# A change to a kernel

A Trainium2 kernel in raw Bass. Each change is traced through the code before it is run; then its result is given, and at the end why.

## The inputs

From the reference program:

~~~python
kernel_name = 'mk_flamingo_gated_d4_seqx_r8_f1e2d4'
~~~

The reference program's inputs, by name, type and shape:

~~~text
x: float32 [8, 128, 256]
ctx_2048: float32 [8, 128, 256]
mask_BxS2_ff1: float32 [8, 128]
g_xattn: float32 [4]
g_ffn: float32 [4]
L0_xattn_wq: float32 [256, 256]
L0_xattn_bq: float32 [256]
L0_xattn_wkv: float32 [512, 256]
L0_xattn_bkv: float32 [512]
L0_xattn_wp: float32 [256, 256]
L0_xattn_bp: float32 [256]
L0_ffn_W_router: float32 [256, 8]
L0_ffn_W_gate: float32 [256, 688]
L0_ffn_W_up: float32 [256, 688]
L0_ffn_W_down: float32 [688, 256]
L0_ffn_sA_gate: float32 [256, 8]
L0_ffn_sB_gate: float32 [8, 688]
L0_ffn_sA_up: float32 [256, 8]
L0_ffn_sB_up: float32 [8, 688]
L0_ffn_sA_down: float32 [688, 8]
L0_ffn_sB_down: float32 [8, 256]
L0_ffn_A_gate: float32 [8, 256, 8]
L0_ffn_B_gate: float32 [8, 8, 688]
L0_ffn_A_up: float32 [8, 256, 8]
L0_ffn_B_up: float32 [8, 8, 688]
L0_ffn_A_down: float32 [8, 688, 8]
L0_ffn_B_down: float32 [8, 8, 256]
L0_ffn_expert_bias: float32 [8]
L1_xattn_Wq: float32 [256, 256]
L1_xattn_bq: float32 [256]
L1_xattn_Wkv: float32 [256, 512]
L1_xattn_bkv: float32 [512]
L1_xattn_Wp: float32 [256, 256]
L1_xattn_bp: float32 [256]
L1_ffn_w1: float32 [704, 256]
L1_ffn_w2: float32 [704, 256]
L1_ffn_w3: float32 [256, 704]
L2_ffn_gate_w: float32 [16, 256]
L2_ffn_w_gate: float32 [16, 256, 176]
L2_ffn_w_up: float32 [16, 256, 176]
L2_ffn_w_down: float32 [16, 176, 256]
L2_ffn_ws_gate: float32 [256, 352]
L2_ffn_ws_up: float32 [256, 352]
L2_ffn_ws_down: float32 [352, 256]
L3_xattn_Wq: float32 [256, 256]
L3_xattn_bq: float32 [256]
L3_xattn_Wk: float32 [256, 256]
L3_xattn_bk: float32 [256]
L3_xattn_Wv: float32 [256, 256]
L3_xattn_bv: float32 [256]
L3_xattn_Wqf: float32 [64, 16]
L3_xattn_Wkf: float32 [64, 16]
L3_xattn_Wo: float32 [256, 256]
L3_xattn_bo: float32 [256]
L3_ffn_weight: float32 [256, 256]
L3_ffn_scale: float32 [256]
L3_ffn_expert_masks: float32 [32, 256, 256]
L3_ffn_router_w: float32 [32, 256]
~~~

## The kernel

This version passes the check below. Parts that the changes do not touch are left out, as marked.

~~~python
from contextlib import ExitStack
import concourse.bass as bass
from concourse import mybir
ALU = mybir.AluOpType
ACT = mybir.ActivationFunctionType
AX = mybir.AxisListType
F32 = mybir.dt.float32
BF16 = mybir.dt.bfloat16
FP16 = mybir.dt.float16
I32 = mybir.dt.int32
P = 128
NB = 8
S = 128
D = 256
DC = D // P
T = NB * S
# ... lines 17 to 22 stand in the diff
Q_MIN = 1e-8
E0, R0, F0 = 8, 8, 688
LR = R0 * (E0 + 1)
F1 = 704
H2, D2 = 8, 16
# ... lines 28 to 35 left out
SPLIT = 3 * HD
def chunks(n):
    return [(a, min(P, n - a)) for a in range(0, n, P)]
class Ring:
    def __init__(self, banks, full, evacuated):
        self.banks, self.full, self.evacuated = banks, full, evacuated
        self.filled = self.taken = 0
    def claim(self, pe, ahead=0):
        n = self.filled + ahead
        if n >= len(self.banks):
            pe.wait_ge(self.evacuated, n - len(self.banks) + 1)
        return self.banks[n % len(self.banks)]
    def fill(self, last_matmul):
        last_matmul.then_inc(self.full, 1)
        self.filled += 1
        return self.filled
    def take(self, eng):
        eng.wait_ge(self.full, self.taken + 1)
        self.taken += 1
        return self.banks[(self.taken - 1) % len(self.banks)]
    def release(self, last_read):
        last_read.then_inc(self.evacuated, 1)
        return self.taken
# ... lines 59 to 68 left out
class Arena:
    def __init__(self, ap):
        self.ap, self.at = ap, 0
    def tile(self, shape, dt=F32):
        n = 1
        for d in shape:
            n *= d
        size = (n * (4 if dt in (F32, I32) else 2) + 3) // 4
        v = self.ap[:, self.at:self.at + size]
        self.at += size
        assert self.at <= self.ap.shape[1], (self.at, self.ap.shape)
        if dt != F32:
            v = v.bitcast(dt)
        if len(shape) > 1:
            names = [f"d{i}" for i in range(len(shape))]
            v = v.rearrange(f"p ({' '.join(names)}) -> p {' '.join(names)}",
                            **{k: d for k, d in zip(names[1:], shape[1:])})
        return v
def bc(ap, shape):
    return ap.to_broadcast(shape)
def build(nc, A, out):
    ctx = ExitStack()
    with ctx:
        sems = {}
        def sig(name):
            if name not in sems:
                sems[name] = ctx.enter_context(nc.semaphore(name))
            return sems[name]
        def sb(name, shape, dt=F32):
            return ctx.enter_context(nc.sbuf_tensor(name, [P] + shape, dt))[...]
# ... lines 99 to 104 stand in the diff
        X = sb("X", [NB, D])
        xn = sb("xn", [NB, D])
# ... lines 107 to 113 stand in the diff
        identf = sb("identf", [P])
        identb = sb("identb", [P], BF16)
        identh = sb("identh", [P], FP16)
        onesf = sb("onesf", [P])
        onesb = sb("onesb", [P], BF16)
        tri = sb("tri", [P], BF16)
        mask8 = sb("mask8", [8])
# ... lines 121 to 125 left out
        pairm = sb("pairm", [2 * HA])
# ... lines 127 to 134 left out
        q8 = sb("q8", [3, NB])
        am = sb("am", [P])
        qs = sb("qs", [P])
        qr = sb("qr", [P])
# ... lines 139 to 151 left out
        arena = sb("arena", [23040])
# ... lines 153 to 155 left out
        a = Arena(weights)
        w_q0, w_kv0, w_p0 = a.tile([DC, D]), a.tile([2 * DC, D]), a.tile([DC, D])
        wqT, wkT, wvT, wpT = [a.tile([DC, D]) for _ in range(4)]
        bq0, bk0 = a.tile([DC]), a.tile([DC])
        a.at = 6144
# ... lines 161 to 172 stand in the diff
        lt12 = a.tile([6 * D])
        sqk, invk = a.tile([NB, D]), a.tile([NB, D])
        a = Arena(weights)
        W1q, W1kv, W1p = a.tile([DC, D]), a.tile([DC, 2 * D]), a.tile([DC, D])
        a.at += 2 * DC
        w1n, w2n = a.tile([6, D]), a.tile([6, D])
        k_stacks = [a.tile([H, 4, HD], BF16)]
        bv2, sv = a.tile([DC]), a.tile([DC])
        a = Arena(arena)
        q_stacks = a.tile([NB, H, 4, HD], BF16)
        qf = a.tile([NB, D])
        a.at = 6208
        KT_odd = a.tile([NB, H // 2, P], BF16)
        k_stacks += [a.tile([H, 4, HD], BF16) for _ in range(3)]
        a.at = 10304
        V1, V1_pairs = a.tile([NB, D], FP16), a.tile([NB // 2, D], FP16)
        size1, inv_wide = a.tile([P]), a.tile([D])
        spare = Arena(vaug.rearrange("p t h d -> p (t h d)"))
        k_stacks += [spare.tile([H, 4, HD], BF16) for _ in range(4)]
        a.at = 12288
        QT, PE1 = a.tile([NB, H // 2, P], BF16), a.tile([2, T])
        a.at = 18928
        KT = [a.tile([NB, H // 2, P], BF16), KT_odd]
        a.at = 18928
        kf = a.tile([NB, D])
        kr = xn
# ... lines 199 to 203 left out
        PT1_late = xn.rearrange("p t d -> p (t d)").bitcast(FP16).rearrange("p (s k q) -> p s k q", k=NB, q=P)
# ... lines 205 to 210 left out
        assert a.at <= 8576
        a.at = 8576
        hparts[1] = a.tile([6, T], FP16)
        p1 = hT[:, 0:2, :].rearrange("p a (b n) -> p (a b) n", n=HALF)
        xparts1 = [hT[:, 2 + i, :].bitcast(FP16).rearrange("p (c n) -> p c n", c=DC) for i in range(2)]
        a = Arena(arena)
        a.at = 8576
# ... lines 218 to 225 left out
        weights_shared = a.at
# ... lines 227 to 244 left out
        kvb = a.tile([NB, 8, 2 * HA])
# ... lines 246 to 252 left out
        def norm_dve(dve, l, add, between=lambda t: None):
            for t in range(NB + 2):
                if t < NB:
                    done = add(t)
# ... lines 257 to 260 left out
                if t < NB:
                    dve.wait_ge(*done)
                    dve.bn_stats(st[:, t, :], X[:, t, :]).then_inc(sig("ln_stats"), 1)
# ... lines 264 to 266 left out
                if t >= 2:
                    k = t - 2
                    dve.wait_ge(sig("ln_rstd"), NB * l + k + 1)
                    dve.tensor_scalar(xn[:, k, :], X[:, k, :], mv[:, k, 0:1], rstd[:, k:k + 1],
                                      ALU.subtract, ALU.mult).then_inc(sig("ln_ready"), 1)
# ... lines 272 to 278 left out
        def keep_clock(pe, unread, times):
            columns = unread.shape[1]
            n = P if columns % P == 0 else columns // 2
            for _ in range(times):
                pe.matmul(unread.rearrange("p (a n) -> p a n", n=n), identh, bc(identh[:, 0:n].unsqueeze(1), [P, columns // n, n]),
                          start=True, stop=True)
        def tokens_T_pe(pe, src, ready, value, waits=(0, 0, 0, 0)):
            for g in range(2):
                half_T_pe(pe, src, ready, value, g, waits if g == 1 else (0, 0, 0, 0))
            return ids["xT", 1]
        def half_T_pe(pe, src, ready, value, g, waits=(0, 0, 0, 0)):
            for c in range(DC):
                bank = ring_a.claim(pe)
                for k in range(4):
                    if c == 0 and waits[k]:
                        keep_clock(pe, ring_a.claim(pe, 1), waits[k])
                    pe.wait_ge(ready, value(4 * g + k))
                    mm = pe.transpose(bank[:, k * P:(k + 1) * P],
                                      src[:, 4 * g + k, c * P:(c + 1) * P], identf)
                ids["xT", g] = ring_a.fill(mm)
        def tokens_logits_pe(pe, l, router, e, ahead, waits=(0, 0, 0, 0), beside=0):
# ... lines 300 to 302 left out
            for t in range(NB):
                if t == ahead:
                    half_T_pe(pe, xn, *ready, 1, waits)
                    keep_clock(pe, ring_a.claim(pe), 2 * beside)
                pe.wait_ge(ring_a.evacuated, ids["xT", t // 4])
# ... lines 308 to 312 left out
        def half_T_act(act, dst, g):
            for c in range(DC):
                bank = ring_a.take(act)
                ring_a.release(act.activation(dst[:, c, g * HALF:(g + 1) * HALF], bank, ACT.Copy))
        def tokens_T_act(act, dst, scale=None):
# ... lines 318 to 325 left out
        def weight_T_pe(pe, w):
            bank = ring_a.claim(pe)
            for c in range(DC):
                for o in range(DC):
                    mm = pe.transpose(bank[:, c * D + o * P:c * D + (o + 1) * P], w[:, o, c * P:(c + 1) * P], identf)
            return ring_a.fill(mm)
        def weight_T_act(act, dst):
            bank = ring_a.take(act)
            src = bank.rearrange("p (c n) -> p c n", c=DC)
            return ring_a.release(act.activation(dst, src, ACT.Copy))
        def qdq_dve(dve, step, tiles, scratch, ready, wait_tile):
            n = len(tiles)
            large, size, inv = (q8[:, i, 0:n] for i in range(3))
            for i, v in enumerate(tiles):
                wait_tile(i)
                step(dve.tensor_reduce(large[:, i:i + 1], v, AX.X, ALU.max, apply_absolute_value=True))
# ... lines 342 to 344 left out
            step(dve.reciprocal(inv, size))
            step.wait()
            first = step.n
            for i, v in enumerate(tiles):
                step(dve.tensor_scalar(scratch[i], v, inv[:, i:i + 1], MAGIC, ALU.mult, ALU.add))
            for i, v in enumerate(tiles):
                step.wait(first + i + 1)
                dve.tensor_scalar(v, scratch[i], MAGIC, size[:, i:i + 1], ALU.subtract, ALU.mult).then_inc(ready, 1)
        def add_bias_pe(pe, bank, bias):
            return pe.matmul(bank[:, 0:D], onesb[0:3, :], bias_parts[0:3, BIASES.index(bias), :], start=False, stop=True)
        def biases_dve(dve, step, i0, i1):
# ... lines 356 to 360 left out
            for i, part in enumerate(parts):
                step(dve.tensor_copy(part, left))
                step.wait()
                if i < 2:
                    step(dve.tensor_tensor(left, left, part, ALU.subtract))
                    step.wait()
            step(dve.tensor_scalar(flat, parts[0], identf[0:3, 0:1], None, ALU.mult))
            for i in (1, 2):
                step.wait()
                r = dve.scalar_tensor_tensor(flat, parts[i], identf[0:3, i:i + 1], flat, ALU.mult, ALU.add)
# ... lines 371 to 373 left out
        def project_pe(pe, w, bias):
            for t in range(NB):
                project_tile_pe(pe, w, bias, t, ring_v)
        def project_tile_pe(pe, w, bias, t, ring):
            bank = ring.claim(pe)
            for c in range(DC):
                pe.matmul(bank[:, 0:D], xT[:, c, t * P:(t + 1) * P], w[:, c, :], start=(c == 0), stop=False)
            ring.fill(add_bias_pe(pe, bank, bias))
        def add_to_x(dve, l, scaled_gate=None, ring=ring_v):
            def add(t):
                bank = ring.take(dve)
                r = dve.scalar_tensor_tensor(X[:, t, :], bank[:, 0:D], gate(l) if scaled_gate is None else scaled_gate,
                                             X[:, t, :], ALU.mult, ALU.add)
# ... lines 387 to 389 left out
        def hidden_pe(pe, wg, wu, cuts, lora=None, first=0, end=None):
            for fc, (f0, fn) in list(enumerate(cuts))[first:end]:
                for g in range(2):
                    for which, w, ring in ((0, wg, ring_a), (1, wu, ring_v)):
                        bank = ring.claim(pe)
                        for c in range(DC):
                            mm = pe.matmul(bank[0:fn, :], w[:, c, f0:f0 + fn], xT[:, c, g * HALF:(g + 1) * HALF],
                                           start=(c == 0), stop=(c == DC - 1 and lora is None))
                        if lora is not None:
                            b, z = lora[which]
                            mm = pe.matmul(bank[0:fn, :], b[0:LR, f0:f0 + fn], z[0:LR, g * HALF:(g + 1) * HALF],
# ... lines 401 to 411 left out
        def hidden_dve(dve, cuts, gated, between=lambda k: None, first=0, end=None):
            for fc, (f0, fn) in list(enumerate(cuts))[first:end]:
                for g in range(2):
# ... lines 415 to 417 left out
                    ring_v.release(dve.tensor_tensor(hT[0:fn, fc, g * HALF:(g + 1) * HALF], bank[0:fn, :],
# ... lines 419 to 424 left out
        def down_pe(pe, w, cuts, lora=None, waits=0):
            for t in range(NB):
                if t == NB - 1:
                    keep_clock(pe, ring_a.claim(pe), waits)
# ... lines 429 to 436 left out
        def first_largest_dve(dve, step, v, e, scratch, one_hot, m, md):
            shape = [P, NB, e]
            step(dve.tensor_reduce(m, v, AX.X, ALU.max))
            step.wait()
            step(dve.tensor_tensor(scratch, v, bc(m.unsqueeze(2), shape), ALU.is_equal))
            step.wait()
            order = bc(desc[:, 0:e].unsqueeze(1), shape)
            step(dve.tensor_tensor(scratch, scratch, order, ALU.mult))
            step.wait()
            step(dve.tensor_reduce(md, scratch, AX.X, ALU.max))
            step.wait()
            step(dve.tensor_tensor(one_hot, order, bc(md.unsqueeze(2), shape), ALU.is_equal))
            step.wait()
        def consts_pool(pool):
            step = Steps(pool, sig("consts"))
            step(pool.memset(identf, 0.0))
            step.wait()
            step(pool.affine_select(out=identf, in_=identf, compare_op=ALU.not_equal, fill=1.0, base=0,
                                    pattern=[[-1, P]], channel_multiplier=1))
# ... lines 456 to 462 stand in the diff
                step(pool.affine_select(out=v, in_=v, compare_op=ALU.not_equal, fill=1.0, base=0,
                                        pattern=[[-1, P]], channel_multiplier=1))
            step(pool.affine_select(out=tri, in_=tri, compare_op=ALU.is_ge, fill=0.0, base=-1,
                                    pattern=[[1, P]], channel_multiplier=-1))
            step(pool.affine_select(out=mask8, in_=mask8, compare_op=ALU.is_ge, fill=0.0, base=0,
                                    pattern=[[-16, 8]], channel_multiplier=1))
            step.wait()
            step(pool.affine_select(out=mask8, in_=mask8, compare_op=ALU.is_ge, fill=0.0, base=15,
                                    pattern=[[16, 8]], channel_multiplier=-1))
            step.wait()
            step(pool.memset(pairm[0:64, 0:HA], 1.0))
            step.wait()
            step(pool.memset(pairm[64:P, HA:2 * HA], 1.0))
            step.wait()
            step(pool.iota(desc, pattern=[[-1, E3]], base=E3, channel_multiplier=0,
                           allow_small_or_imprecise_dtypes=True))
            step(pool.iota(slot0, pattern=[[CAP, E2]], base=0, channel_multiplier=0,
                           allow_small_or_imprecise_dtypes=True))
            step(pool.iota(trash, pattern=[[2 * P, NB]], base=SLOTS, channel_multiplier=2,
# ... lines 482 to 488 stand in the diff
            for i in range(2):
# ... lines 490 to 496 stand in the diff
                half_T_pe(pe, cx, sig(f"cx{g}_loaded"), lambda t: 16, g)
            pe.wait_ge(sig("wkv0_loaded"), 16)
            for k in range(2):
                n = weight_T_pe(pe, w_kv0[:, DC * k:DC * (k + 1), :])
            pe.wait_ge(ring_a.evacuated, n)
            ids["wkv0_turned"] = n
            def heads(w, x):
                for o in range(DC):
                    for g in range(2):
                        bank = ring_a.claim(pe)
                        for c in range(DC):
                            mm = pe.matmul(bank, w[:, c, o * P:(o + 1) * P], x[:, c, g * HALF:(g + 1) * HALF],
                                           start=(c == 0), stop=(c == DC - 1))
                        n = ring_a.fill(mm)
                return n
            ids["kT0"] = heads(wkT, cT)
            pe.wait_ge(sig("consts"), N_CONSTS)
# ... lines 514 to 521 left out
            pe.wait_ge(sig("w0_ready"), 2 * DC)
            weight_T_pe(pe, w_p0)
            pe.wait_ge(sig("kv1_loaded"), 32)
            keys1_pe(pe, 0, 6)
            n = tokens_T_pe(pe, xn, sig("xq_ready"), lambda t: t + 1)
# ... lines 527 to 561 stand in the diff
            pe.wait_ge(ring_a.evacuated, ids["xT", 1])
            pe.wait_ge(sig("biases_split"), 2)
            project_pe(pe, wpT, "L0_xattn_bp")
        def xa0_act(act):
            tokens_T_act(act, cT)
# ... lines 567 to 577 stand in the diff
                bank = ring_a.take(act)
                ring_a.release(act.activation(vaug[:, t, :, 0:HD], bank[:, 0:D].rearrange("p (h d) -> p h d", h=H), ACT.Copy))
            act.wait_ge(sig("small0_loaded"), 64)
            act.activation(gates, gates_raw, ACT.Tanh).then_inc(sig("gates_ready"), 1)
            for dst in (wqT, wpT):
                weight_T_act(act, dst)
# ... lines 584 to 614 stand in the diff
            for w in (w_q0, w_p0):
                qdq_dve(dve, step, [w[:, o, :] for o in range(DC)], [tmp[:, o, :] for o in range(DC)], sig("w0_ready"),
                        lambda i: None)
            dve.wait_ge(sig("x_loaded"), 16)
            norm_dve(dve, 0, lambda t: (sig("x_loaded"), 16))
            qdq_dve(dve, step, [xn[:, t, :] for t in range(NB)], [tmp[:, t, :] for t in range(NB)], sig("xq_ready"),
# ... lines 621 to 623 left out
            def scale_out(b, large0):
                size, inv = (q8[:, i, b:b + 1] for i in (1, 2))
                step.wait(large0)
                step(dve.tensor_scalar(size, q8[:, 0, b:b + 1], 1.0 / 127.0, Q_MIN, ALU.mult, ALU.max))
                step.wait()
                step(dve.reciprocal(inv, size))
                step.wait()
            def round_out(b):
                step(dve.tensor_scalar(tmp[:, b, :], xn[:, b, :], q8[:, 2, b:b + 1], MAGIC, ALU.mult, ALU.add))
# ... lines 633 to 666 stand in the diff
            norm_dve(dve, 1, add_to_x(dve, 0))
        CUTS0 = chunks(F0)
        def ff0_pe(pe):
            half_T_pe(pe, xn, sig("ln_ready"), lambda t: NB + t + 1, 0)
            values1_pe(pe, 0)
            half_T_pe(pe, xn, sig("ln_ready"), lambda t: NB + t + 1, 1)
            bank = ring_a.claim(pe)
            keep_clock(pe, bank, 2)
            pe.wait_ge(ring_a.evacuated, ids["xT", 1])
            pe.wait_ge(sig("ff0_loaded"), 16 * FF0_LOADS)
            for t in range(NB):
                keep_clock(pe, ring_a.claim(pe, 1), 1 + t % 2)
                for c in range(DC):
                    mm = pe.matmul(bank[:, t * E0:(t + 1) * E0], xT[:, c, t * P:(t + 1) * P], Wr[:, c, :],
                                   start=(c == 0), stop=(c == DC - 1))
            ids["router0"] = ring_a.fill(mm)
            for w in (Ag, Au):
                for g in range(2):
                    bank = ring_v.claim(pe)
                    for c in range(DC):
                        mm = pe.matmul(bank[0:LR, :], w[:, c, :], xT[:, c, g * HALF:(g + 1) * HALF],
# ... lines 688 to 691 left out
            for g in range(2):
                bank = ring_a.claim(pe)
                for k in range(4):
                    mm = pe.transpose(bank[0:LR, k * P:(k + 1) * P],
                                      w72[:, 4 * g + k, :, :].rearrange("p a b -> p (a b)"), identf)
# ... lines 697 to 703 left out
            for g in range(2):
                bank = ring_v.claim(pe)
                for fc, (f0, fn) in enumerate(CUTS0):
                    mm = pe.matmul(bank[0:LR, :], Ad[0:fn, fc, :], hT[0:fn, fc, g * HALF:(g + 1) * HALF],
# ... lines 708 to 711 left out
        def ff0_act(act):
            half_T_act(act, xT, 0)
            act.wait_ge(sig("kv1_loaded"), 32)
            values1_act(act, 0)
            half_T_act(act, xT, 1)
# ... lines 717 to 719 left out
            for g in range(2):
                bank = ring_a.take(act)
                ring_a.release(act.activation(w72T[0:LR, g * HALF:(g + 1) * HALF], bank[0:LR, :], ACT.Copy))
# ... lines 723 to 725 left out
        def ff0_dve(dve, step):
# ... lines 727 to 732 left out
            step(dve.tensor_tensor(v, sc, bc(ebias.unsqueeze(1), [P, NB, E0]), ALU.add))
# ... lines 734 to 742 left out
            step(dve.tensor_reduce(total, sel, AX.X, ALU.add))
# ... lines 744 to 748 left out
            step(dve.tensor_tensor(sel, sel, bc(m.unsqueeze(2), [P, NB, E0]), ALU.mult))
            step.wait()
            dve.tensor_copy(w72[:, :, 1:, :], bc(sel.unsqueeze(3), [P, NB, E0, R0])).then_inc(sig("w72_ready"), 1)
            dve.wait_ge(ring_a.evacuated, ids["w72T"])
            for z in (zg, zu):
                for g in range(2):
                    bank = ring_v.take(dve)
                    h = slice(g * HALF, (g + 1) * HALF)
                    ring_v.release(dve.tensor_tensor(z[0:LR, h], bank[0:LR, :], w72T[0:LR, h], ALU.mult))
            def between(k):
                if k == 0:
                    magnitudes12_dve(dve, step)
                elif k % 2 == 0 and k <= 8:
                    inverse_norms_dve(dve, step, "k2", k - 2, 2, invk)
                elif k == 1:
                    for c in range(DC):
                        value_steps1(dve, step, c)
                elif k in (3, 5):
                    quantise_k1(dve, step, k // 2 - 1)
                elif k in (7, 9):
# ... lines 769 to 776 left out
            for g in range(2):
                bank = ring_v.take(dve)
                h = slice(g * HALF, (g + 1) * HALF)
# ... lines 780 to 835 left out
        inv = qr[:, 0:H]
# ... lines 837 to 853 left out
        def value_steps1(dve, step, c):
            large, size, inv = (v[:, c:c + 1] for v in v_steps())
# ... lines 856 to 860 left out
            dve.reciprocal(inv, size).then_inc(sig("v_steps_ready"), 1)
# ... lines 862 to 880 left out
        def quantise_k1(dve, step, i):
# ... lines 882 to 888 left out
            dve.tensor_tensor(v, v, bc(size.unsqueeze(2), [P, n, HD]), ALU.mult).then_inc(sig("k1_quantised"), 1)
# ... lines 890 to 918 left out
        def xa1_pe(pe):
# ... lines 920 to 931 left out
            for t in range(NB):
                if t % 4 == 0:
                    pe.wait_ge(ring_a.evacuated, ids["xT", t // 4])
# ... lines 935 to 941 left out
            def values(c0, k0, k1):
                for k in range(k0, k1, 2):
                    for which in range(3):
                        for c in range(c0, c0 + GROUP, 2):
# ... lines 946 to 951 left out
                            at = k + which // 2
# ... lines 953 to 955 left out
            def step(j, c0):
# ... lines 957 to 994 left out
                if m is not None and c % H == H - 1:
                    wait_step(pe, "inv_repeated", row_tile(j, c))
                    wait_turned(pe, j, c - TURN_EVERY + 1 + TURN_AT)
                    for chunk in range(DC):
                        mm = pe.matmul(psum[:, TURN_BANK, chunk * P:(chunk + 1) * P], inv_wide[:, chunk * P:(chunk + 1) * P],
                                       identf, start=True, stop=True)
# ... lines 1001 to 1011 left out
        def xa1_act(act):
            def repeat(p):
                act.wait_ge(sig("q1_rounded"), p + 1)
                s = q_stacks[:, 2 * p:2 * p + 2, :, :, :].rearrange("p t h w d -> p (t h) w d")
                act.activation(s[:, :, 1:4, :], bc(s[:, :, 0:1, :], [P, 2 * H, 3, HD]), ACT.Copy).then_inc(sig("q1_repeated"), 1)
# ... lines 1017 to 1023 left out
            def step(j, c0):
                m, c = trails(j, c0, LAG_TURN)
                if m is not None and by_tensor(c):
                    wait_turn_pe(act, j, c)
                    act.activation(pt1(c, 1).rearrange("p s k q -> p (s k q)"), turn_bank, ACT.Copy).then_inc(sig("y1_copied"), 1)
                m, c = trails(j, c0, LAG_SPREAD)
                if m is not None and c % H == H - 1:
                    t = row_tile(j, c)
                    wait_step(act, "sums1_spread", t)
                    wait_step(act, "o1_read", t + -1)
                    act.activation(scale1.rearrange("p c q -> p (c q)"), psum[:, TURN_BANK, 0:DC * P], ACT.Copy)                       .then_inc(sig("scale1_ready"), 1)
                n, c = trails(j, c0, 0)
                if n is None:
                    return
                if isinstance(j, int) and c == LATE_AT["repeat"]:
                    repeat(LATE_PAIR)
                wait_step(act, "m1_ready", n)
                wait_step(act, "y1_ready", n + -3)
                act.activation(pe1(c), psum[:, score_banks(c), :].rearrange("p a b -> p (a b)"), ACT.Exp,
                               scale=-1.0, bias=am[:, bass.ds(n, 1)], accum_out=qs[:, bass.ds(n, 1)]).then_inc(sig("p1_ready"), 1)
# ... lines 1044 to 1069 left out
        def xa1_dve(dve, step):
# ... lines 1071 to 1074 left out
            def quantise_steps(p):
# ... lines 1076 to 1080 left out
                dve.tensor_scalar(s[:, :, 0, :], v, MAGIC, MAGIC, ALU.add, ALU.subtract).then_inc(sig("q1_rounded"), 1)
# ... lines 1082 to 1091 left out
            def read_outputs(j, c):
# ... lines 1093 to 1096 left out
                for i in range(2):
                    for chunk in range(DC):
                        at = (2 * chunk + i) * P
# ... lines 1100 to 1110 left out
            def core_step(j, c0):
# ... lines 1112 to 1123 left out
                if m is not None and c % H == H - 1:
                    wait_step(dve, "p1_ready", m)
                    wait_step(dve, "o1_ready", row_tile(j, c) + -1)
                    dve.reciprocal(inv, qs[:, bass.ds(row_tile(j, c) * H, H)]).then_inc(sig("sums1_inverted"), 1)
            core(dve, core_step, LAG_INVERT)
            dve.wait_ge(sig("w3_loaded"), 16 * 2 * DC)
            dve.tensor_reduce(gam[:, 2:3], w3n, AX.XY, ALU.add, apply_absolute_value=True).then_inc(sig("w_sums"), 1)
# ... lines 1131 to 1148 left out
        def loads1(sp):
# ... lines 1150 to 1152 left out
            full = F1 // P
# ... lines 1154 to 1179 left out
        def ternary_dve(dve, step, k, w, np_, scratch, done):
# ... lines 1181 to 1183 left out
            dve.scalar_tensor_tensor(w, w, thr[0:np_, k:k + 1], low, ALU.is_gt, ALU.subtract).then_inc(sig("ternary"), 1)
            dve.wait_ge(sig("ternary"), done)
# ... lines 1186 to 1189 left out
        def ff1_pe(pe):
            pe.wait_ge(sig("ternary"), 4)
            pe.wait_ge(ring_p.evacuated, 6)
            for w in (w1n, w2n):
# ... lines 1194 to 1199 left out
                for c in range(DC):
                    for f0, fn in CUTS1[4:]:
                        at = c * (F1 - 4 * P) + f0 - 4 * P
# ... lines 1203 to 1223 left out
            for i in range(3):
                bank = ring_a.claim(pe)
                for fc in (2 * i, 2 * i + 1):
                    f0, fn = CUTS1[fc]
                    for c in range(DC):
                        at = (fc % 2) * D + c * P
# ... lines 1230 to 1273 left out
        def ff1_dve(dve, step):
            split = sig("x1_split")
            for g in range(2):
                dve.wait_ge(ring_a.evacuated, ids["xT", "ff1", g])
# ... lines 1278 to 1280 left out
                dve.scalar_tensor_tensor(rest, x, X_SCALE, first, ALU.mult, ALU.subtract).then_inc(split, 1)
# ... lines 1282 to 1286 left out
            for k in range(n + 1):
# ... lines 1288 to 1295 left out
                if k >= 1:
# ... lines 1297 to 1299 left out
                    dve.tensor_tensor(hparts[1][0:fn, fc, half], p1[0:fn, (k - 1) % 4, :], hparts[0][0:fn, fc, half],
                                      ALU.subtract).then_inc(sig("h1_split"), 1)
# ... lines 1302 to 1323 left out
        def inverse_norms_dve(dve, step, which, t0, tn, inv):
            dve.wait_ge(ring_a.evacuated, ids[which, t0 // 2])
# ... lines 1326 to 1329 left out
        def keys2_pool(pool):
# ... lines 1331 to 1337 left out
            _, _, inv = v_steps()
            for c in range(DC):
# ... lines 1340 to 1342 left out
                pool.tensor_scalar(vqT[:, c, :], vT[:, c, :], MAGIC, None, ALU.subtract).then_inc(sig("vq_ready"), 1)
# ... lines 1344 to 1355 left out
        def masked_keys(pool, b):
            pool.tensor_tensor(keys_of_pair(b), bc(cx[:, b, :].unsqueeze(1), [P, 2, D]),
                               bc(par.unsqueeze(2), [P, 2, D]), ALU.mult).then_inc(sig("km_ready"), 1)
# ... lines 1359 to 1419 left out
        def xa2_act(act):
            for i in range(4):
                act.wait_ge(sig("ln_ready"), 4 * NB + 2 * i + 2)
                act.activation(sq2[:, 2 * i:2 * i + 2, :], xn[:, 2 * i:2 * i + 2, :], ACT.Square).then_inc(sig("q2_squares"), 1)
            for i in range(4):
                norms_act(act, i, inv2)
            for p in range(2 * STEPS2):
# ... lines 1427 to 1430 left out
                at = pair_banks(p)
# ... lines 1432 to 1434 left out
        def xa2_pool(pool):
            pool.wait_ge(ring_a.full, ids["q2", 3])
# ... lines 1437 to 1440 left out
        def xa2_dve(dve, step):
            for b in range(NB):
                inverse_norms_dve(dve, step, "q2", b, 1, inv2)
                dve.wait_ge(sig("q2_inverse"), b + 1)
                dve.tensor_tensor(xn[:, b, :], xn[:, b, :], inv2[:, b, :], ALU.mult).then_inc(sig("q2_ready"), 1)
            def add(b):
# ... lines 1447 to 1453 left out
                dve.tensor_tensor(X[:, b, :], X[:, b, :], share, ALU.add).then_inc(sig("x2_added"), 1)
# ... lines 1455 to 1520 left out
        def ff2_act(act):
# ... lines 1522 to 1525 left out
            act.activation(probs2, probs2, ACT.Exp).then_inc(sig("route_exp_ready"), 1)
# ... lines 1527 to 1532 left out
            for e in range(E2 + 2):
                if e < E2:
                    bank = ring_a.take(act)
                    if e >= 2:
                        act.wait_ge(ring_v.full, ids["expert", 1, e - 2])
# ... lines 1538 to 1546 left out
        def ff2_dve(dve, step):
# ... lines 1548 to 1596 left out
            for e in range(E2):
                bank = ring_v.take(dve)
                dve.wait_ge(ring_a.evacuated, ids["expert", 0, e])
                if e >= 2:
                    dve.wait_ge(ring_a.full, ids["expert_out", e - 2])
# ... lines 1602 to 1617 left out
        def ff2_pool(pool):
            consts3_pool(pool)
            pool.wait_ge(sig("moe_in_zeroed"), 32)
            for k in range(2):
                pool.wait_ge(sig("routed"), 3 * (k + 1))
                for t in range(NB):
                    pool.indirect_dma_start(moe_in[:, :], bass.IndirectOffsetOnAxis(ap=slots[k][0][:, t:t + 1], axis=0),
                                            xn[:, t, :], None).then_inc(sig("scattered"), 16)
# ... lines 1626 to 1641 left out
        def loads_ff2_weights(sp):
# ... lines 1643 to 1646 left out
            full = IS2 // P
# ... lines 1648 to 1650 left out
        def ff2_sp(sp):
# ... lines 1652 to 1659 left out
            for i in range(E2 // 4):
                if i == 3:
                    sp.wait_ge(ring_v.full, ids["shared_done"])
# ... lines 1663 to 1678 left out
        def xa3_pe(pe):
# ... lines 1680 to 1688 left out
            def heads(i, x, at):
                for o in range(DC):
                    for g in range(2):
                        bank = ring_a.claim(pe)
                        for c in range(DC):
                            mm = pe.matmul(bank, w3T4[:, i, c, o * P:(o + 1) * P], x[:, c, g * HALF:(g + 1) * HALF],
                                           start=(c == 0), stop=(c == DC - 1))
                        ids[at] = ring_a.fill(mm)
# ... lines 1697 to 1704 left out
            def keys(b):
                banks = [ring_a.claim(pe, i) for i in range(2)]
# ... lines 1707 to 1721 left out
            for b in range(NB + 1):
                if b == NB - 2:
                    tokens_T_pe(pe, xn, sig("ln_ready"), lambda t: 6 * NB + t + 1)
                if b == NB - 1:
                    pe.wait_ge(ring_a.evacuated, ids["xT", 1])
# ... lines 1727 to 1762 left out
        def xa3_act(act):
            act.wait_ge(ring_v.full, ids["shared_done"])
# ... lines 1765 to 1769 left out
            def heads(dst, bias):
                for o in range(DC):
                    for g in range(2):
                        bank = ring_a.take(act)
                        ring_a.release(act.activation(dst[:, o, g * HALF:(g + 1) * HALF], bank, ACT.Identity, bias=bias[:, o:o + 1]))
            heads(kT3, bk2)
            act.wait_ge(sig("l3_loaded"), 16 * L3_LOADS)
            act.activation(vaug[:, :, :, HD], bc(key_mask.unsqueeze(2), [P, NB, H]), ACT.Copy).then_inc(sig("mask_ready"), 1)
            for t in range(NB):
                bank = ring_a.take(act)
                ring_a.release(act.activation(vaug[:, t, :, 0:HD], bank[:, 0:D].rearrange("p (h d) -> p h d", h=H), ACT.Identity,
                                              scale=key_mask[:, t:t + 1]))
            for b in range(NB):
# ... lines 1783 to 1786 left out
                if b >= 2:
                    act.wait_ge(ring_v.full, ids["kv", b - 2])
# ... lines 1789 to 1811 left out
        def keys3_dve(dve, step):
# ... lines 1813 to 1816 left out
            dve.scalar_tensor_tensor(w3n3, w3n3, 0.25, low, ALU.is_gt, ALU.subtract).then_inc(sig("wq3_ready"), 1)
# ... lines 1818 to 1828 left out
        def xa3_dve(dve, step):
            for t in range(NB):
                bank = ring_v.take(dve)
                o = bank[:, 0:H * HA].rearrange("p (h d) -> p h d", h=H)
                den, inv = am[:, t * H:(t + 1) * H], qr[:, t * H:(t + 1) * H]
# ... lines 1834 to 1864 left out
        WALK = NB + EP3 - 1
# ... lines 1866 to 1890 left out
        def ff3_pe(pe):
# ... lines 1892 to 1911 left out
            for g in range(2):
                for i, x in enumerate(xnat):
                    banks = [ring_a.claim(pe)]
                    if ring_a.filled + 1 >= len(ring_a.banks):
                        pe.wait_ge(ring_a.evacuated, ring_a.filled + 2 - len(ring_a.banks))
# ... lines 1917 to 1941 left out
        def ff3_act(act):
# ... lines 1943 to 1946 left out
            act.activation(scr3, probs3, ACT.Exp).then_inc(sig("route_exp_ready"), 1)
            for g in range(2):
                for i in range(2):
                    for c in range(DC):
                        bank = ring_a.take(act)
                        at = (i * DC + c) * T + g * HALF
# ... lines 1953 to 1955 left out
            for i in range(NB):
                done = act.value_load(finished[0:1, i:i + 1], min_val=1, max_val=ring_v.taken + WALK)
                act.wait_ge(ring_v.evacuated, done)
                act.activation(acc3[:, i, :], acc3[:, i, :], ACT.Identity, scale=meta_sorted[:, i, 1:2]).then_inc(sig("weighted"), 1)
        def ff3_dve(dve, step):
            shape = [P, NB, E3]
            split = sig("x_split")
            for g in range(2):
# ... lines 1964 to 1967 left out
                dve.scalar_tensor_tensor(rest, x, X_SCALE, first, ALU.mult, ALU.subtract).then_inc(split, 1)
# ... lines 1969 to 1980 left out
            dve.tensor_tensor(hot3, bc(code3.unsqueeze(2), shape), order, ALU.is_equal).then_inc(sig("hot_ready"), 1)
# ... lines 1982 to 1984 left out
            with nc.allow_low_precision(reason="whole numbers up to 8"):
                dve.tensor_reduce(counts3, above3, AX.X, ALU.add).then_inc(sig("counts_ready"), 1)
# ... lines 1987 to 2019 left out
            dve.tensor_scalar(pair_of_i, pair_of, 1.0, float(DC * 2 * D), ALU.subtract, ALU.mult).then_inc(sig("walk_ready"), 1)
# ... lines 2021 to 2053 left out
            for j in range(WALK):
                if j % 8 == 0:
                    dve.load(regs, tile_of_i[0:1, j:j + 8])
                at = dve.snap(regs[j % 8], min_val=0, max_val=(NB - 1) * P)
# ... lines 2058 to 2067 left out
        def consts3_pool(pool):
            done = sig("consts3")
# ... lines 2070 to 2072 left out
            pool.iota(places, pattern=[[P, NB]], base=0, channel_multiplier=1, **exact).then_inc(done, 1)
            pool.wait_ge(done, 1)
            pool.tensor_copy(meta.bitcast(I32)[:, :, 0], places).then_inc(done, 1)
            pool.iota(tiles3, pattern=[[1, NB]], base=0, channel_multiplier=0, **exact).then_inc(done, 1)
            pool.iota(pairs3, pattern=[[1, EP3]], base=0, channel_multiplier=0, **exact).then_inc(done, 1)
            pool.iota(steps3, pattern=[[1, N_WALK]], base=1, channel_multiplier=0, **exact).then_inc(done, 1)
        def count_pool(pool):
            pool.wait_ge(ring_v.full, ids["kv", NB - 1])
# ... lines 2081 to 2100 left out
        def loads0(sp):
# ... lines 2102 to 2117 left out
            sp.wait_ge(ring_a.full, ids["wkv0_turned"])
            load(sp, W1kv, A["L1_xattn_Wkv"].rearrange("(c p) n -> p c n", p=P), "kv1_loaded")
            load_column(sp, bv2, A["L1_xattn_bkv"][D:2 * D].rearrange("(c p) -> p c", p=P), "kv1_loaded")
            full = F0 // P
# ... lines 2122 to 2193 left out
~~~

## The check

Each version is built for the chip and then run in the instruction-level simulator with its race detector on. The run must end, and the outputs must be finite and agree with the reference within bounds. A version can fail by a data race, a semaphore race, a deadlock, NaN or inf, wrong values, a read of memory that it has not written, or a refusal by the build. The simulator fills memory that was never written with NaN and refuses most reads of bytes that still belong to an earlier tile.

## Change 1, to the kernel above

~~~diff
--- before.py
+++ after.py
@@ -17,6 +17,8 @@
 H = 16
 HD = D // H
 HA = HD + 1
+WIDE = 32
+PAD_V = WIDE - HA
 HALF = T // 2
 MAGIC = 1.5 * 2.0 ** 23
 LN_EPS = 1e-5
@@ -99,6 +101,7 @@
         psum = ctx.enter_context(nc.psum_tensor("psum", [P, 8, 512], F32))[...]
         ring_a = Ring([psum[:, i, :] for i in range(4)], sig("act_bank_full"), sig("act_bank_evacuated"))
         ring_v = Ring([psum[:, i, :] for i in range(4, 8)], sig("dve_bank_full"), sig("dve_bank_evacuated"))
+        ring_t = Ring([psum[:, i, :] for i in (2, 3)], sig("turned0_full"), sig("turned0_copied"))
         ring_p = Ring([psum[:, i, :] for i in (4, 5, 0, 1, 2, 3)], sig("token_bank_full"), sig("token_bank_evacuated"))
         ids = {}
         x_done = {}
@@ -107,7 +110,8 @@
         xT = sb("xT", [DC, T])
         cx = sb("cx", [NB, D])
         cT = sb("cT", [DC, T])
-        vaug = sb("vaug", [NB, H, HA])
+        vaug_flat = sb("vaug", [NB * H * HA + PAD_V])
+        vaug = vaug_flat[:, 0:NB * H * HA].rearrange("p (t h d) -> p t h d", h=H, d=HA)
         hT = sb("hT", [6, T])
         tmp = hT[:, 4:6, :].rearrange("p a (b d) -> p (a b) d", d=D)
         sg = sb("sg", [2, HALF])
@@ -161,12 +165,15 @@
         Wr, ebias = a.tile([DC, E0]), a.tile([E0])
         a = Arena(arena)
         qT0, kT0 = a.tile([DC, T]), a.tile([DC, T])
-        kBD0 = a.tile([2, DC, H // DC, S])
+        kBD0 = a.tile([2, DC, 4, S])
+        mask4 = a.tile([4])
         SH = a.tile([4, 4, S])
         PT0 = a.tile([4, 4 * S])
         Wg, Wu, Wd = a.tile([DC, F0]), a.tile([DC, F0]), a.tile([6, D])
         Ag, Au, Ad = a.tile([DC, LR]), a.tile([DC, LR]), a.tile([6, LR])
         Bg, Bu, Bd = a.tile([F0]), a.tile([F0]), a.tile([D])
+        a.at = 20976
+        OT0 = a.tile([2, 4 * S])
         a = Arena(arena)
         w72, w72T = a.tile([NB, E0 + 1, R0]), a.tile([T])
         zg, zu, zd = a.tile([T]), a.tile([T]), a.tile([T])
@@ -456,7 +463,7 @@
             pool.memset(xT, 0.0).then_inc(sig("zeros_ready"), 1)
             for v, x in ((identb, 0.0), (identh, 0.0), (onesf, 1.0), (onesb, 1.0), (tri, 1.0), (mask8, 1.0),
                          (pairm, 0.0), (neg_half, -0.5), (m1024, -1024.0),
-                         (vaug[:, :, :, HD:HA], 1.0)):
+                         (vaug[:, :, :, HD:HA], 1.0), (vaug_flat[:, NB * H * HA:], 0.0)):
                 step(pool.memset(v, x))
             step.wait()
             for v in (identb, identh):
@@ -482,7 +489,7 @@
                            allow_small_or_imprecise_dtypes=True))
             step.wait()
         N_IDENTITY = 2
-        N_CONSTS = 11 + 3 + 2 + 6
+        N_CONSTS = 11 + 4 + 2 + 6
         def consts_dve(dve, step):
             dve.wait_ge(sig("consts"), N_CONSTS)
             step(dve.tensor_copy(blk16, bc(mask8.unsqueeze(2), [P, 8, 16])))
@@ -490,7 +497,9 @@
                 step(dve.tensor_reduce(par[:, i:i + 1], mask8[:, i::2], AX.X, ALU.add))
             step.wait()
         STEPS0 = NB * 4
-        LAG_T0, LAG_V0 = 2, 3
+        LAG_T0, LAG_V0, LAG_C0, LAG_O0 = 2, 3, 4, 5
+        def out0(b):
+            return psum[:, b % 2, :]
         def xa0_pe(pe):
             pe.wait_ge(sig("consts"), N_IDENTITY)
             for g in range(2):
@@ -527,35 +536,48 @@
             pe.wait_ge(ring_a.evacuated, n)
             n = heads(wqT, xT)
             pe.wait_ge(ring_a.evacuated, n)
-            for n in range(STEPS0 + LAG_V0):
-                if n < STEPS0:
+            for n in range(STEPS0 + LAG_O0):
+                if n < STEPS0 and n % 2 == 0:
                     b, i = divmod(n, 4)
                     pe.wait_ge(sig("kbd_ready"), 2 * b + i // 2 + 1)
-                    bank = ring_v.claim(pe)
-                    ids["s0", n] = ring_v.fill(pe.matmul(
-                        bank, qT0[:, i // 2, b * S:(b + 1) * S],
-                        kBD0[:, b % 2, i // 2, 4 * (i % 2):4 * (i % 2) + 4, :].rearrange("p h k -> p (h k)"), start=True, stop=True))
+                    if n >= LAG_V0:
+                        pe.wait_ge(sig("p0_ready"), n - LAG_V0 + 1)
+                    banks = ring_v.claim(pe), ring_v.claim(pe, 1)
+                    for k in range(2):
+                        ids["s0", n + k] = ring_v.fill(pe.matmul(
+                            banks[k], qT0[64 * k:64 * k + 64, i // 2, b * S:(b + 1) * S],
+                            kBD0[64 * k:64 * k + 64, b % 2, i // 2, :, :].rearrange("p h k -> p (h k)"), start=True, stop=True))
+                b, i = divmod(n - LAG_O0, 4)
+                if b >= 0 and i == 3:
+                    pe.wait_ge(sig("out0_copied"), b + 1)
+                    for j in range(4):
+                        mm = pe.transpose(out0(b)[:, j * P:(j + 1) * P], OT0[:, b % 2, j * S:(j + 1) * S], identf)
+                    mm.then_inc(sig("out0_turned"), 1)
                 m = n - LAG_T0
                 if 0 <= m < STEPS0:
-                    bank = ring_a.claim(pe)
+                    bank = ring_t.claim(pe)
                     keep_clock(pe, bank, {0: 2}.get(m, 0))
                     pe.wait_ge(sig("p0_ready"), m + 1)
                     for j in range(4):
                         mm = pe.transpose(bank[:, j * S:(j + 1) * S], SH[:, m % 4, j, :], identf)
-                    ids["t0", m] = ring_a.fill(mm)
+                    ids["t0", m] = ring_t.fill(mm)
                 m = n - LAG_V0
-                if m >= 0:
+                if 0 <= m < STEPS0:
                     b, i = divmod(m, 4)
-                    if m == STEPS0 - 2:
+                    if i == 0 and b >= 2:
+                        pe.wait_ge(sig("out0_read"), b - 1)
+                    keep_clock(pe, out0(b), {0: 4}.get(m, 0))
+                    pe.wait_ge(ring_t.evacuated, ids["t0", m])
+                    for j in range(4):
+                        at = (b * H + 4 * i + j) * HA
+                        mm = pe.matmul(out0(b)[WIDE * j:WIDE * (j + 1), i * S:(i + 1) * S], vaug_flat[:, at:at + WIDE],
+                                       PT0[:, m % 4, j * S:(j + 1) * S], start=True, stop=True)
+                    mm.then_inc(sig("v0_done"), 1)
+                    if m == STEPS0 - 1:
+                        pe.wait_ge(sig("out0_read"), NB - 1)
+                        half_T_pe(pe, xn, sig("oq_ready"), lambda t: t + 1, 0)
                         keys1_pe(pe, 6, 7)
-                    bank = ring_v.claim(pe)
-                    keep_clock(pe, bank, {0: 4, STEPS0 - 3: 3}.get(m, 0))
-                    pe.wait_ge(ring_a.evacuated, ids["t0", m])
-                    for j in range(4):
-                        mm = pe.matmul(bank[:, j * HA:(j + 1) * HA], PT0[:, m % 4, j * S:(j + 1) * S], vaug[:, b, 4 * i + j, :],
-                                       start=True, stop=True)
-                    ids["v0", m] = ring_v.fill(mm)
-            half_T_pe(pe, xn, sig("oq_ready"), lambda t: t + 1, 0)
+            pe.wait_ge(sig("out0_read"), NB)
             keys1_pe(pe, 7, NB)
             half_T_pe(pe, xn, sig("oq_ready"), lambda t: t + 1, 1)
             keep_clock(pe, ring_a.claim(pe), 2)
@@ -567,11 +589,12 @@
             for dst in (wkT, wvT):
                 weight_T_act(act, dst)
             act.wait_ge(sig("small0_loaded"), 64)
-            def heads(dst, bias):
+            def heads(dst, bias, scale=1.0):
                 for o in range(DC):
                     for g in range(2):
                         bank = ring_a.take(act)
-                        ring_a.release(act.activation(dst[:, o, g * HALF:(g + 1) * HALF], bank, ACT.Identity, bias=bias[:, o:o + 1]))
+                        ring_a.release(act.activation(dst[:, o, g * HALF:(g + 1) * HALF], bank, ACT.Identity, bias=bias[:, o:o + 1],
+                                                      scale=scale))
             heads(kT0, bk0)
             act.wait_ge(sig("consts"), N_CONSTS)
             for t in range(NB):
@@ -584,31 +607,43 @@
             keys1_act(act, 0, 6)
             act.wait_ge(sig("moe_in_zeroed"), 32)
             tokens_T_act(act, xT)
-            heads(qT0, bq0)
-            for n in range(STEPS0 + LAG_T0):
+            act.wait_ge(sig("bq0_scaled"), 1)
+            heads(qT0, bq0, HD ** -0.5)
+            for n in range(STEPS0 + LAG_C0):
+                b, i = divmod(n - LAG_C0, 4)
+                if b >= 0 and i == 3:
+                    act.wait_ge(sig("v0_done"), 4 * b + 4)
+                    if b >= 2:
+                        act.wait_ge(sig("out0_turned"), b - 1)
+                    act.activation(OT0[:, b % 2, :], out0(b), ACT.Copy).then_inc(sig("out0_copied"), 1)
+                m = n - LAG_T0
+                if 0 <= m < STEPS0:
+                    if m >= 4:
+                        act.wait_ge(sig("v0_done"), m - 3)
+                    bank = ring_t.take(act)
+                    ring_t.release(act.activation(PT0[:, m % 4, :], bank, ACT.Copy))
                 if n < STEPS0:
                     act.wait_ge(ring_v.evacuated, ids["s0", n])
                     p = SH[:, n % 4, :, :]
-                    act.activation(p, p, ACT.Exp, scale=HD ** -0.5).then_inc(sig("p0_ready"), 1)
-                m = n - LAG_T0
-                if m >= 0:
-                    if m >= 4:
-                        act.wait_ge(ring_v.full, ids["v0", m - 4])
-                    bank = ring_a.take(act)
-                    ring_a.release(act.activation(PT0[:, m % 4, :], bank, ACT.Copy))
+                    act.activation(p[:, 3, :], ring_v.banks[(ids["s0", n] - 1) % 4][:, 3 * S:], ACT.Exp, bias=am[:, 4 * n + 3:4 * n + 4])
+                    act.activation(p[:, 0:3, :], p[:, 0:3, :], ACT.Exp).then_inc(sig("p0_ready"), 1)
+            half_T_act(act, xT, 0)
             keys1_act(act, 6, 7)
-            half_T_act(act, xT, 0)
             keys1_act(act, 7, NB)
             half_T_act(act, xT, 1)
         def xa0_pool(pool):
+            pool.wait_ge(sig("small0_loaded"), 64)
+            pool.tensor_scalar(bq0, bq0, HD ** -0.5, None, ALU.mult).then_inc(sig("bq0_scaled"), 1)
             pool.wait_ge(ring_a.evacuated, ids["kT0"])
             pool.wait_ge(sig("xq_ready"), NB)
+            pool.tensor_tensor(mask4, mask8[:, 0:4], mask8[:, 4:8], ALU.add).then_inc(sig("mask4_ready"), 1)
+            pool.wait_ge(sig("mask4_ready"), 1)
             for b in range(NB):
                 for c in range(DC):
                     if b >= 2:
                         pool.wait_ge(ring_v.full, ids["s0", 4 * (b - 2) + 3])
-                    pool.tensor_tensor(kBD0[:, b % 2, c, :, :], bc(kT0[:, c, b * S:(b + 1) * S].unsqueeze(1), [P, 8, S]),
-                                       bc(mask8.unsqueeze(2), [P, 8, S]), ALU.mult).then_inc(sig("kbd_ready"), 1)
+                    pool.tensor_tensor(kBD0[:, b % 2, c, :, :], bc(kT0[:, c, b * S:(b + 1) * S].unsqueeze(1), [P, 4, S]),
+                                       bc(mask4.unsqueeze(2), [P, 4, S]), ALU.mult).then_inc(sig("kbd_ready"), 1)
         def xa0_dve(dve, step):
             biases_dve(dve, step, 0, FIRST_BIASES)
             dve.wait_ge(sig("w0_loaded"), 16 * 2)
@@ -633,34 +668,32 @@
                 step.wait()
                 dve.tensor_scalar(xn[:, b, :], tmp[:, b, :], MAGIC, q8[:, 1, b:b + 1], ALU.subtract, ALU.mult)\
                    .then_inc(sig("oq_ready"), 1)
-            for n in range(STEPS0 + LAG_V0):
+            for n in range(STEPS0 + LAG_O0):
                 if n < STEPS0:
+                    dve.wait_ge(ring_v.full, ids["s0", n | 1])
                     bank = ring_v.take(dve)
                     s = bank.rearrange("p (j k) -> p j k", j=4)
                     mx = am[:, 4 * n:4 * n + 4]
-                    step(dve.tensor_reduce(mx, s, AX.X, ALU.max))
+                    step(dve.tensor_reduce(mx, s, AX.X, ALU.max, negate=True))
                     step.wait()
                     if n >= 4:
-                        dve.wait_ge(ring_a.full, ids["t0", n - 4])
-                    ring_v.release(dve.tensor_tensor(SH[:, n % 4, :, :], s, bc(mx.unsqueeze(2), [P, 4, S]), ALU.subtract))
-                m = n - LAG_V0
-                if m >= 0:
-                    b, i = divmod(m, 4)
-                    bank = ring_v.take(dve)
-                    o = bank[:, 0:4 * HA].rearrange("p (h d) -> p h d", h=4)
-                    inv = qr[:, 4 * m:4 * m + 4]
+                        dve.wait_ge(ring_t.full, ids["t0", n - 4])
+                    ring_v.release(dve.tensor_tensor(SH[:, n % 4, 0:3, :], s[:, 0:3, :], bc(mx[:, 0:3].unsqueeze(2), [P, 3, S]), ALU.add))
+                b, i = divmod(n - LAG_O0, 4)
+                if b >= 0 and i == 3:
+                    dve.wait_ge(sig("out0_turned"), b + 1)
+                    o = out0(b).rearrange("p (h d) -> p h d", d=WIDE)
+                    inv = qr[:, H * b:H * (b + 1)]
                     step(dve.reciprocal(inv, o[:, :, HD]))
                     step.wait()
-                    done = ring_v.release(dve.tensor_tensor(
-                        xn[:, b, 4 * HD * i:4 * HD * (i + 1)].rearrange("p (h d) -> p h d", h=4), o[:, :, 0:HD],
-                        bc(inv.unsqueeze(2), [P, 4, HD]), ALU.mult))
-                    if i == 3:
-                        dve.wait_ge(ring_v.evacuated, done)
-                        large0 = step(dve.tensor_reduce(q8[:, 0, b:b + 1], xn[:, b, :], AX.X, ALU.max, apply_absolute_value=True))
-                    elif i == 0 and b >= 1:
-                        scale_out(b - 1, large0)
-                    elif i == 1 and b >= 1:
-                        round_out(b - 1)
+                    dve.tensor_tensor(xn[:, b, :].rearrange("p (h d) -> p h d", h=H), o[:, :, 0:HD],
+                                      bc(inv.unsqueeze(2), [P, H, HD]), ALU.mult).then_inc(sig("out0_read"), 1)
+                    dve.wait_ge(sig("out0_read"), b + 1)
+                    large0 = step(dve.tensor_reduce(q8[:, 0, b:b + 1], xn[:, b, :], AX.X, ALU.max, apply_absolute_value=True))
+                elif b >= 1 and i == 0:
+                    scale_out(b - 1, large0)
+                elif b >= 1 and i == 1:
+                    round_out(b - 1)
             scale_out(NB - 1, large0)
             round_out(NB - 1)
             dve.wait_ge(sig("gates_ready"), 1)
~~~

### Trace

1. Hunks in order.
 - Constants: WIDE = 32, PAD_V = 32 - 17 = 15.
 - ring_t over banks 2 and 3, with semaphores turned0_full and turned0_copied.
 - vaug becomes a view of vaug_flat, 8*16*17 + 15 = 2191 floats; consts_pool gains a memset of the pad; N_CONSTS goes from 22 to 23.
 - kBD0 shrinks to [2, DC, 4, S]; mask4 and OT0 (at 20976) are new in the arena.
 - PE loop: paired score matmuls on 64-row halves, turned outputs in banks 0 and 1 (out0), back-transposes, and a moved half_T_pe and keys1_pe.
 - ACT: scale in heads, the OT0 copy, a fourth Exp read from PSUM, moved half_T_act.
 - Pool: bq0 scaling, mask4.
 - DVE: negated max, add, one read per batch.

2. Constants count. The memset loop had 10 entries (identb, identh, onesf, onesb, tri, mask8, pairm, neg_half, m1024, vaug ones) and gains one. N_CONSTS rises by one. The xa0_pe waits use N_IDENTITY = 2 and N_CONSTS, so the count agrees.

3. Arena. qT0 and kT0 take 2048 each, 4096 together. kBD0 goes from 2*2*8*128 = 4096 to 2048. mask4 adds 4, SH 2048, PT0 2048, total 10244. Wg and Wu take 1376 each, Wd 1536: 14532. Ag, Au 144 each, Ad 432: 15252. Bg, Bu 688 each, Bd 256: 16884. OT0 spans 20976 to 22000 of 23040. Who else is there during layer 0? KT and kf start at 18928; kf is 2048 long and ends at 20976, exactly where OT0 starts. KT is 8*8*128 bf16 = 4096 words, 18928 to 23024, layer 1. Who writes KT before OT0 is finished? keys1_pe and keys1_act run during layer 0, but kf ends at 20976 and the placement is deliberate. QT and PE1 at 12288: QT 4096 words to 16384, PE1 2*1024 words to 18432 or so. Layer 1's KT writers are not printed; they follow k1_quantised in ff0_dve. OT0's last reader is the PE transpose of batch 7, before out0_read 8, before the layer 1 norm. Closed on that chain.
 V1 at 10304 and V1_pairs: FP16 8*256/2 = 1024 and 512 words, so 10304 to 11840, then size1 and inv_wide to 12224. They overlap Wg both before and after, with its position moved by -2044: Wg formerly 12288 to 13664, now 10244 to 11620.

4. Is that shift a conflict? Before: 4096 + 4096 + 2048 + 2048 = 12288, so Wg began at 12288, just above V1 and inv_wide (10304 to 12224). values1_act is called inside ff0_act: `half_T_act(act, xT, 0)`, `act.wait_ge(sig("kv1_loaded"), 32)`, `values1_act(act, 0)`. That runs while Wg must be live, since hidden_pe reads it later in ff0. Now Wg occupies 10244 to 11620 and Wu 11620 to 12996, so V1's 10304 to 11328 lies inside Wg. values1_act's destination is not printed: it may be vT, given `vT[:, c, :]` in keys2_pool, with V1 written later from vqT. The diff removes 2048 and adds 4. In the old layout QT at 12288 also overlapped Wg, so QT is written only after ff0; the same may hold of V1, which needs quantised values, v_steps and a transposition.

5. k_stacks: KT_odd 6208 to 8256 overlapped kBD0 and SH; further stacks 8256 to 10304 (three of 16*4*16 bf16 = 512 words each, 8256 to 9792). In `between(k)` during ff0, quantise_k1 is called from DVE, and k_stacks are written while Wg is in use; the stacks end at 9792, below 10244, so they do not meet Wg. kBD0 and mask4 are dead then. `a.at = 10304` put V1 above them, and old PT0 ended at 12288. So region 6208 to 12288 was free of the ff0 weights during ff0, the old layout's exact boundary, and V1, V1_pairs, size1 and inv_wide sit in it. This strongly suggests the region is used for early layer 1 work in ff0. size1 and inv_wide are among it, and V1 too, yet their writers are in elided lines: value_steps1 writes through v_steps, elsewhere.

6. Who could write V1 in ff0? `pool.tensor_scalar(vqT[:, c, :], ...)` with vq_ready in keys2_pool follows v_steps_ready from value_steps1 at k == 1 in ff0's between. So Pool rounds values during ff0. V1 comes from PE transposes of vqT, read out by an engine; that would be in ff0 or xa1's start, not printed. The weight loads of ff0 land early: loads0 issues them on the sync queue, so their destination now begins at 10244.

7. Loads against the attention buffers. PT0 now ends at 10244 and Wg begins there, with no overlap; early loads are harmless to SH and PT0. End of Bd at 16884 is below kf at 18928.

8. Score pairs. `banks = ring_v.claim(pe), ring_v.claim(pe, 1)`, then two fills: claim with ahead 1 waits for filled + 1 - 4 + 1. Ring_v had DVE takers; each n takes one, and release is the DVE add. ids["s0", n] is set for both. `qT0[64*k:64*k+64]` against kBD0 rows 64k: row tiles 0 and 64 into different banks, so no row-tile collision. mask4 = mask8[:, 0:4] + mask8[:, 4:8]: head h of 4 covers rows 16h and 64+16h. Heads 8(i//2) + 4k + j match i = 2(i//2) + k. Correct.

9. ACT reads s banks after release. DVE releases the bank after subtracting three heads; ACT waits ring_v.evacuated and reads `[:, 3*S:]` from bank (id-1)%4. The guard is `pe.wait_ge(sig("p0_ready"), n - LAG_V0 + 1)`: at n = 4, p0_ready 2, covering steps 0 and 1, whose banks are those refilled by 4 and 5. p0_ready rides the second activation, and ACT is strict FIFO, so the earlier one has finished reading in order. Bank index needs base: ring_v before may hold other fills, but both use filled mod 4. At the end, later ring_v users follow out0_read. DVE and ACT on the same bank are ordered by evacuated. am includes the negated max for head 3, written before the add; evacuated follows it. SH head 3 overwrite at n ≥ 4 by ACT: the reader is PE's transpose n-4, and DVE waited on ring_t.full of n-4 before the add ACT waits for. Closed.

10. Banks 0 to 3 are shared between ring_a, ring_t and out0. Before the loop PE waits ring_a.evacuated for all heads. keys1_pe(6, 7) and half_T_pe follow out0_read ≥ 7 at m = 31, n = 34. At that point half_T_pe claims ring_a banks, depending on the position of filled modulo 4; batch 7's out0 is bank 1, and its writes at m = 31 precede it. half_T_pe fills two banks, keys1_pe(6, 7) maybe two. Bank 1 must not be touched until out0_read 8. Counting ring_a fills: 4 (cx), 2 (wk, wv), 4 (kT0), values 8 possibly on ring_v or ring_a, 2 (wq, wp), keys 6 times some, 4, 4. The order half_T first then keys was chosen, with keys(7) after out0_read 8, consistent with filled ≡ 2 or so. ring_t banks 2 and 3 at t0 31 are evacuated before m = 31's product.

11. Deadlock check at the tail. PE at n = 34 waits oq_ready 4 for batches 0 to 3, long done. ACT's half_T_act comes after its loop, which ends at n = 35 with v0_done 32, issued before half_T_pe. PE at n = 36, i = 3, waits out0_copied 8: ACT reaches it before half_T_act. half_T_pe and keys fill at most four banks without ACT. ACT order half, keys(6), keys(7), half matches PE.

12. Uninitialised words. out0 columns: 17 of 32 used, the others read the next heads' vaug or pad zeros, all written. The last head, at = 127*17 = 2159, +32 = 2191. Exact. The vaug readers wait on N_CONSTS and evacuated copies. The matmul output at partitions 32j takes column tile j; all four fall in one bank on separate quadrants.

13. bq0 scaled on Pool after small0_loaded 64, ACT waits bq0_scaled. Scale*(x) + bias*scale: right.

14. Weighing. The attention rewrite closes everywhere traced. The riskiest new access is ACT's late read of the released score bank, closed by the p0_ready wait. The remaining exposure is Wg sliding down over V1, whose ff0-time writers are not printed.

Verdict before the run: it passes the check (chance of passing: 57 in 100).

### Result

The version failed with a data race.

~~~text
RaceCondition: Single-core race (core 0)
WRITE(arena) without proper synchronization with prior op WRITE(arena) that updates ff0_loaded to 16, but this WRITE only waited on ff0_loaded >= 0. The prior op is SDMA packets on HWDGE queue of SP (qSPDynamicHW) engines 0,1,2,3,4,5,6,7,8,9,10,11,12,13,14,15 (#21 on engine 0).
Prior Instruction I-11018 :  SP DMACopy out=[dt.float32@arena_set+10244:[[23040, 128], [688, 2], [1, 688]]] in=[dt.float32@in_L0_ffn_W_gate_set:[[688, 128], [88064, 2], [1, 688]]] queue=qSPDynamicHW mode=Copy oob_is_err=True cce_op=AluOpType.bypass single_packet=False ant_dge_precooked=True  update:S[ff0_loaded]+=16
Current Instruction I-10135 :  PL Memset out=[dt.bfloat16@arena_set+20656:[[46080, 128], [64, 16], [1, 16]]] mode=Const constant=0  update:S[k1_padded]++1
~~~

## Trying a fix

The prior write is the SP load of `Wg` at word 10244; the current one is a Pool memset at bf16 element 20656, word 10328. Step 5 misplaces the stacks: `KT_odd` has 8*8*128 bf16, or 4096 words, and ends at 10304. The three following `k_stacks` of 512 words occupy 10304 to 11840. The memset starts 24 words into the first, at slot 3 of its `[H, 4, HD]` layout. Shrinking `kBD0` and adding `mask4` moved `Wg` from 12288 to 10244, so it covers 10244 to 11620. The memset does not wait on `ff0_loaded`; ordering it would still leave both users in the same live bytes. The repair must restore the separation: start `Wg` at 12288. `Wu` at 11620 overlaps too, and moves with it.

~~~diff
--- before.py
+++ after.py
@@ -170,4 +170,5 @@
         SH = a.tile([4, 4, S])
         PT0 = a.tile([4, 4 * S])
+        a.at = 12288
         Wg, Wu, Wd = a.tile([DC, F0]), a.tile([DC, F0]), a.tile([6, D])
         Ag, Au, Ad = a.tile([DC, LR]), a.tile([DC, LR]), a.tile([6, LR])
~~~

The feed-forward weights again fill 12288 to 18928: 6640 words, ending where `kf` begins. The stacks end at 11840, `PT0` at 10244, and `OT0` keeps 20976 to 22000, so no weight load meets them. The arena total is unchanged. The remaining risk is a second fault hidden by this stop, likely in the left-out waits before the stack memsets in `vaug` or the later writes of `KT` over `OT0`. The printed attention waits close, which favours a pass. Chance of passing: 83 in 100.

The patched version passed the check.

The run confirms that moving `Wg` back to 12288 removes the race, and that the check finds no second fault behind it; the patched version was not run on a chip. The patch cures the fault by making the bytes disjoint and adds no wait. It gives up the 2044 words from 10244 to 12288 in that view, and keeps the attention rewrite.

## Why change 1 failed

The rule is the checker's: two writes to the same bytes need an order between them. The Trainium skill's architecture page agrees that unsynchronised access to the same memory is a real hazard. Before the change disjoint addresses protected these lines, with no wait needed. A chip could be harmed: either zeros land in gate weights or weights land in the key padding. Which write comes last is not shown.

The trace in hindsight. Step 5 went wrong. It wrote "KT_odd 6208 to 8256" and "the stacks end at 9792, below 10244, so they do not meet Wg", although step 3 had given 4096 words for the identically shaped `KT`.

Step 5 also had the other half: it knew `quantise_k1` is called in `between(k)` during ff0. Correct sizes would have put layer 1 key stacks under live ff0 weights before the run.

Step 3 said of `V1` to `inv_wide` that "They overlap Wg both before and after"; before the change they did not, since they end at 12224 and `Wg` began at 12288, as step 4 itself says. Step 4 saw the slide and the overlap with `V1`, then excused it because `QT` at 12288 already overlapped `Wg`; that says nothing about buffers below 12288. Step 14 then named only `V1` as the remaining exposure and left out the stacks, which lie on the same words. Step 3 also leaned on "the placement is deliberate" for `OT0`, which proves nothing. Step 10 left the bank count at "or so". The patched version keeps the `OT0` address and the bank order unchanged, and it passed.

To carry over. When resizing, adding or removing a tile in a bump-allocated arena moves later tiles, recompute in words every overlaid view, `a.at` constants included. For each tile that a moved tile newly meets, check that any two accesses to the shared bytes, at least one of them a write, are ordered, and that neither tile is overwritten while its contents are still needed.
